# A change to a kernel

A Trainium2 kernel in raw Bass. Each change is traced through the code before it is run; then its result is given, and at the end why.

## The inputs

From the reference program:

~~~python
kernel_name = 'mk_adj_resnorm_d1_adj_512_66fe6e'
_drawn_inputs = setup_inputs
def setup_inputs(seed: int = 0):
    np.random.seed(seed)
    _w = jnp.asarray
    def _rec_inputs():
        import jax
        import jax.numpy as jnp
        _gk = jax.random.key(seed)
        x = 7.22e-05 + 1 * jax.random.normal(jax.random.fold_in(_gk, 1), (128, 128, 512), jnp.float32)
        _a = jax.random.bernoulli(jax.random.fold_in(_gk, 2), 0.03125, (128, 128, 128))
        _a = jnp.logical_or(_a, jnp.swapaxes(_a, -1, -2))
        _a = jnp.logical_or(_a, jnp.eye(128, dtype=bool))
        _af = _a.astype(jnp.float32)
        _af = _af * jax.random.uniform(jax.random.fold_in(_gk, 3), (128, 128, 128), jnp.float32, 0.05, 1)
        adj = _af
        return x, adj
    x, adj = _rec_inputs()
    def _L0_gnn_setup():
        import jax, jax.numpy as jnp
        import numpy as np
        EPS_LN = 1e-05
        def hypergraph_conv(x, adj, W, b):
            N, C, _ = adj.shape
            H = (adj != 0).astype(x.dtype)
            w = adj.reshape(N, -1)[:, :C]
            xw = jnp.einsum('ncd,hd->nch', x, W)
            Dn = jnp.einsum('nce,ne->nc', H, w)
            Dn = jnp.where(Dn > 0, 1.0 / Dn, 0.0)
            Be = H.sum(axis=1)
            Be = jnp.where(Be > 0, 1.0 / Be, 0.0)
            m = Be[:, :, None] * jnp.einsum('nce,nch->neh', H, xw)
            out = Dn[:, :, None] * jnp.einsum('nce,neh->nch', H, m)
            return out + b
        def layer_norm(x, g, b):
            mu = jnp.mean(x, axis=-1, keepdims=True)
            var = jnp.var(x, axis=-1, keepdims=True)
            return (x - mu) * jax.lax.rsqrt(var + EPS_LN) * g + b
        key = jax.random.key(seed)
        ks = jax.random.split(key, 4)
        N, C, Din, Dh, Dout = (16, 1024, 512, 1024, 512)
        x = jax.random.normal(ks[0], (N, C, Din), dtype=jnp.float32)
        adj = jax.random.uniform(ks[1], (N, C, C), dtype=jnp.float32, minval=0.1, maxval=1.0)
        W1 = jax.random.normal(ks[2], (Dh, Din), dtype=jnp.float32) * (1.0 / np.sqrt(Din))
        b1 = jnp.zeros((Dh,), dtype=jnp.float32)
        gamma = jnp.ones((Dh,), dtype=jnp.float32)
        beta = jnp.zeros((Dh,), dtype=jnp.float32)
        W2 = jax.random.normal(ks[3], (Dout, Dh), dtype=jnp.float32) * (1.0 / np.sqrt(Dh))
        b2 = jnp.zeros((Dout,), dtype=jnp.float32)
        return {'x': x, 'adj': adj, 'W1': W1, 'b1': b1, 'gamma': gamma, 'beta': beta, 'W2': W2, 'b2': b2}
    _L0_gnn_all = _L0_gnn_setup()
    _L0_gnn_in = {k: v for k, v in _L0_gnn_all.items() if k in ('W1', 'b1', 'gamma', 'beta', 'W2', 'b2', )}
    del _L0_gnn_all
    return {
        "x": x,
        "adj": adj,
        "L0_gnn_W1": _L0_gnn_in["W1"],
        "L0_gnn_b1": _L0_gnn_in["b1"],
        "L0_gnn_gamma": _L0_gnn_in["gamma"],
        "L0_gnn_beta": _L0_gnn_in["beta"],
        "L0_gnn_W2": _L0_gnn_in["W2"],
        "L0_gnn_b2": _L0_gnn_in["b2"],
    }
def setup_inputs(seed=0):
    import zlib
    import numpy as np
    out = dict(_drawn_inputs(seed))
    spreads = {'L0_gnn_b1': (0.0, 0.1),
     'L0_gnn_gamma': (1.0, 0.2),
     'L0_gnn_beta': (0.0, 0.1),
     'L0_gnn_b2': (0.0, 0.1)}
    factors = {}
    for name, (base, spread) in spreads.items():
        noise = np.random.default_rng([zlib.crc32(name.encode()), seed]).standard_normal(out[name].shape)
        drawn = base * np.exp(spread * noise) if base else spread * noise
        out[name] = jnp.asarray(drawn.astype(out[name].dtype))
    for name, factor in factors.items():
        out[name] = (out[name] * factor).astype(out[name].dtype)
    return out
~~~

## The kernel

This version passes the check below. Lines that stand in the diff are not repeated here, as marked.

~~~python
from contextlib import ExitStack
import concourse.bass as bass
from concourse import mybir
F32 = mybir.dt.float32
F32R = mybir.dt.float32r
ALU = mybir.AluOpType
ACT = mybir.ActivationFunctionType
AX = mybir.AxisListType
P = 128
GB = 4
COLS = GB * P
EPS = 1e-5
TINY = 1.2e-38
def adj_resnorm_kernel(nc, x, adj, w1t, b1, gamma, beta, w2t, b2, out):
    N, C, DI = x.shape
    DH = w1t.shape[1]
    assert C == P and N % GB == 0 and DI == COLS and w2t.shape == (DH, DI)
    NB = N // GB
    DT = DI // P
    HT = DH // P
    MAIN = 3
    assert (HT + GB) % MAIN == 0 and HT >= 8 and DT == 4 and GB == 4
    x_v = x.rearrange("(n g) c d -> n c g d", g=GB)
    adj_v = adj.rearrange("(n g) c e -> n c g e", g=GB)
    w_v = adj[:, 0, :].rearrange("(n g) e -> n g e", g=GB)
    out_v = out.rearrange("(n g) c d -> n c g d", g=GB)
    w1_v = w1t.rearrange("(t p) h -> p t h", p=P)
    w2_v = w2t.rearrange("(t p) d -> p t d", p=P)
    with ExitStack() as ctx:
        def sb(name, shape, dt=F32):
            return ctx.enter_context(nc.sbuf_tensor(name, shape, dt))
        def bank(name):
            return ctx.enter_context(nc.psum_tensor(name, [P, COLS], F32))
        def sem(name):
            return ctx.enter_context(nc.semaphore(name))
        w1h = sb("w1h", [P, DT, DH], F32R)
        w1l = sb("w1l", [P, DT, DH], F32R)
        w2h = sb("w2h", [P, HT, DI], F32R)
# ... lines 39 to 45 stand in the diff
        b2b = sb("b2b", [P, DI])
        wbb = sb("wbb", [P, DI])
        neghalf = sb("neghalf", [P, GB])
        adj_sb = sb("adj_sb", [P, GB, P])
        wrow = sb("wrow", [P, GB, P])
        x_sb = sb("x_sb", [P, GB, DI])
        hw = sb("hw", [P, GB, P])
        dnh = sb("dnh", [P, GB, P])
        ht_sb = sb("ht_sb", [P, GB, P])
        beht = sb("beht", [P, GB, P])
        dnht = sb("dnht", [P, GB, P])
# ... lines 57 to 70 stand in the diff
        yl = sb("yl", [P, 2, DI], F32R)
        resid = sb("resid", [P, GB, DI])
        t_sb = sb("t_sb", [P, GB, DI])
        bns = sb("bns", [P, GB, 6])
        p_main = [bank(f"p_main{i}") for i in range(MAIN)]
        p_at = [bank(f"p_at{i}") for i in range(2)]
# ... lines 77 to 115 stand in the diff
        def _(sp):
            def load_adj(b):
# ... lines 118 to 130 stand in the diff
                load_adj(b)
            def step(b, adj_too, x_too):
                if adj_too:
                    next_adj(b + 2)
                if x_too:
                    sp.wait_ge(at_done, DT * b + DT)
                    sp.wait_ge(resid_ready, GB * b + GB)
                    sp.dma_start(x_sb[:], x_v[b + 1]).then_inc(x_loaded, 16)
# ... lines 139 to 144 stand in the diff
            step(NB - 1, False, False)
            sp.wait_ge(stored, 16 * NB)
        @block.tensor
        def _(pe):
            def transposes(src, dst, done):
# ... lines 150 to 157 stand in the diff
                pe.wait_ge(ht_ready, b + 1)
                transposes(dnh, prep4, dnht_done)
            def prep_g(b):
                pe.wait_ge(beht_ready, b + 1)
                pe.wait_ge(dnht_ready, b + 1)
                for g in range(GB):
                    last = pe.matmul(prep4[:, g], beht[:, g], dnht[:, g], start=True, stop=True)
                last.then_inc(gt_done, 1)
            def aggregate_x(b, dt, first=False):
                if dt == 0:
                    pe.wait_ge(gt_ready, b + 1)
                    pe.wait_ge(x_loaded, 16 * b + 16)
                if not (first and dt < 2):
                    pe.wait_ge(atl_ready, DT * b + dt - 1)
                for g in range(GB):
                    last = pe.matmul(p_at[dt % 2][:, g * P:(g + 1) * P], x_sb[:, g, dt * P:(dt + 1) * P],
                                     gt[:, g], start=True, stop=True)
                last.then_inc(at_done, 1)
            def hidden(b, ht, first):
                if ht < MAIN:
                    if not first:
                        pe.wait_ge(ys_ready, GB * b)
                else:
                    pe.wait_ge(r_ready, HT * b + ht - MAIN + 1)
                acc = p_main[ht % MAIN]
                for dt in range(DT):
                    if ht == 0:
                        pe.wait_ge(ath_ready, DT * b + dt + 1)
                    cols = slice(ht * P, (ht + 1) * P)
                    pe.matmul(acc[:], w1h[:, dt, cols], ath[:, dt], start=dt == 0, stop=False)
                    pe.matmul(acc[:], w1l[:, dt, cols], ath[:, dt], start=False, stop=False)
                    if ht == 0:
                        pe.wait_ge(atl_ready, DT * b + dt + 1)
                    last = pe.matmul(acc[:], w1h[:, dt, cols], atl[:, dt], start=False, stop=dt == DT - 1)
                last.then_inc(z_done, 1)
            def project(b, g):
                step = HT + g
                if g < GB - 1:
                    pe.wait_ge(r_ready, HT * b + step - MAIN + 1)
                else:
                    pe.wait_ge(ys_ready, GB * b + 1)
                acc = p_main[step % MAIN]
                cols = slice(g * P, (g + 1) * P)
                for ht in range(HT):
                    if g == 0:
                        pe.wait_ge(rh_ready, HT * b + ht + 1)
                        pe.wait_ge(rl_ready, HT * b + ht + 1)
                    pe.matmul(acc[:], rh[:, ht, cols], w2h[:, ht], start=ht == 0, stop=False)
                    pe.matmul(acc[:], rh[:, ht, cols], w2l[:, ht], start=False, stop=False)
                    last = pe.matmul(acc[:], rl[:, ht, cols], w2h[:, ht], start=False, stop=ht == HT - 1)
# ... lines 208 to 271 stand in the diff
            def copy_dnht(b):
                act.wait_ge(dnht_done, b + 1)
                act.activation(dnht[:], prep4, ACT.Copy).then_inc(dnht_ready, 1)
            def copy_gt(b):
                act.wait_ge(gt_done, b + 1)
                act.activation(gt[:], prep4, ACT.Copy).then_inc(gt_ready, 1)
# ... lines 278 to 317 stand in the diff
                    if not last_batch:
                        split_at(b + 1, g)
                    act.wait_ge(ys_ready, GB * b + g + 1)
                    act.activation(yh[:, g % 2], ys[:, g % 2], ACT.Copy).then_inc(yh_ready, 1)
            batches(act, body)
        @block.vector
        def _(dve):
            def guarded_reciprocal(s, n0, total, pos, safe, rec, res):
                dve.tensor_scalar(pos, total, 0.0, None, ALU.is_gt).then_inc(s, 1)
                dve.tensor_scalar(safe, total, TINY, None, ALU.max).then_inc(s, 1)
                dve.wait_ge(s, n0 + 2)
                dve.reciprocal(rec, safe).then_inc(s, 1)
                dve.wait_ge(s, n0 + 3)
                dve.tensor_tensor(res, rec, pos, ALU.mult).then_inc(s, 1)
                dve.wait_ge(s, n0 + 4)
            def prep_dn(b, first=False):
                n = DN_STEPS * b
                dve.wait_ge(adj_loaded, 16 * b + 16)
                dve.wait_ge(wrow_loaded, 16 * b + 16)
                dve.scalar_tensor_tensor(hw[:], adj_sb[:], 0.0, wrow[:], ALU.not_equal, ALU.mult).then_inc(dnorm, 1)
                dve.wait_ge(dnorm, n + 1)
                dve.tensor_reduce(dsum, hw[:], AX.X, ALU.add).then_inc(dnorm, 1)
                dve.wait_ge(dnorm, n + 2)
                guarded_reciprocal(dnorm, n + 2, dsum, dpos, dsafe, drec, dn)
                if not first:
                    dve.wait_ge(dnht_done, b)
                for g in range(GB):
                    last = dve.tensor_scalar(dnh[:, g], adj_sb[:, g], 0.0, dn[:, g:g + 1], ALU.not_equal, ALU.mult)
                last.then_inc(dnh_ready, 1)
            def prep_be(b, first=False):
                n = BE_STEPS * b
                dve.wait_ge(adjt_done, b + 1)
                dve.tensor_scalar(ht_sb[:], prep4, 0.0, None, ALU.not_equal).then_inc(ht_ready, 1)
                dve.wait_ge(ht_ready, b + 1)
                dve.tensor_reduce(deg, ht_sb[:], AX.X, ALU.add).then_inc(benorm, 1)
                dve.wait_ge(benorm, n + 1)
                guarded_reciprocal(benorm, n + 1, deg, bpos, bsafe, brec, be)
                if not first:
                    dve.wait_ge(gt_done, b)
                for g in range(GB):
                    last = dve.tensor_scalar(beht[:, g], ht_sb[:, g], be[:, g:g + 1], None, ALU.mult)
                last.then_inc(beht_ready, 1)
            def split_at(b, dt):
                dve.wait_ge(ath_ready, DT * b + dt + 1)
# ... lines 362 to 396 stand in the diff
                dve.scalar_tensor_tensor(resid[:, g], x_sb[:, g], 2.0, b2b[:], ALU.mult, ALU.add)\
                   .then_inc(resid_ready, 1)
# ... lines 399 to 411 stand in the diff
                    dve.wait_ge(rstd1_ready, b + 1)
                dve.wait_ge(y_done, GB * b + g + 1)
                dve.scalar_tensor_tensor(ys[:, g % 2], p_main[(HT + g) % MAIN][:], rstd1[:, g:g + 1], wbb[:],
                                         ALU.mult, ALU.add).then_inc(ys_ready, 1)
            def split_y(b, g):
                dve.wait_ge(yh_ready, GB * b + g + 1)
                dve.tensor_tensor(yl[:, g % 2], ys[:, g % 2], yh[:, g % 2].bitcast(F32), ALU.subtract)\
                   .then_inc(yl_ready, 1)
            def add_residual(b, g, first):
                if g == 0 and not first:
                    dve.wait_ge(stored, 16 * b)
                dve.wait_ge(agg_done, GB * b + g + 1)
                dve.tensor_tensor(t_sb[:, g], p_agg[:], resid[:, g], ALU.add).then_inc(t_ready, 1)
                dve.wait_ge(t_ready, GB * b + g + 1)
                dve.bn_stats(bns[:, g], t_sb[:, g]).then_inc(bns_ready, 1)
            def last_norm(b):
                dve.wait_ge(bns_ready, GB * b + GB)
                n = VAR2_STEPS * b
                mean_even, m2_even, mean_odd, m2_odd = (bns[:, :, i] for i in (1, 2, 4, 5))
                dve.tensor_tensor(mean2, mean_even, mean_odd, ALU.add).then_inc(var2_steps, 1)
                dve.tensor_tensor(diff2, mean_even, mean_odd, ALU.subtract).then_inc(var2_steps, 1)
                dve.tensor_tensor(var2, m2_even, m2_odd, ALU.add).then_inc(var2_steps, 1)
                dve.wait_ge(var2_steps, n + 3)
                dve.tensor_scalar(mean2, mean2, 0.5, None, ALU.mult).then_inc(var2_steps, 1)
                dve.scalar_tensor_tensor(diff2, diff2, 0.25, diff2, ALU.mult, ALU.mult).then_inc(var2_steps, 1)
                dve.tensor_scalar(var2, var2, 1.0 / DI, EPS, ALU.mult, ALU.add).then_inc(var2_steps, 1)
                dve.wait_ge(var2_steps, n + 6)
                dve.tensor_tensor(var2, var2, diff2, ALU.add).then_inc(var2_steps, 1)
                dve.wait_ge(rstd2_ready, b + 1)
                for g in range(GB):
# ... lines 442 to 461 stand in the diff
                    if g == 0 and not last_batch:
# ... lines 463 to 474 stand in the diff
            pool.memset(ident[:], 0.0).then_inc(zeroed_ident, 1)
# ... lines 476 to 497 stand in the diff
    import numpy as np
    import concourse.bacc as bacc
    from concourse.bass_utils import run_bass_kernel_spmd
    def tiles(vector):
        return np.asarray(vector).reshape(-1, P).T
    given = dict(zip(_INS, (x, adj, np.asarray(L0_gnn_W1).T, tiles(L0_gnn_b1), tiles(L0_gnn_gamma),
                            tiles(L0_gnn_beta), np.asarray(L0_gnn_W2).T, L0_gnn_b2)))
    nc = bacc.Bacc("TRN2", target_bir_lowering=False, num_devices=1)
    arrays, args = {}, []
    for name, a in given.items():
        a = np.ascontiguousarray(a)
        arrays[name] = a
        args.append(nc.dram_tensor(name, a.shape, mybir.dt.from_np(a.dtype), kind="ExternalInput").ap())
    args.append(nc.dram_tensor("out", x.shape, F32, kind="ExternalOutput").ap())
    adj_resnorm_kernel(nc, *args)
    r = run_bass_kernel_spmd(nc, [arrays], core_ids=[0])
    return r.results[0]["out"]
~~~

## The check

Each version is built for the chip and then run in the instruction-level simulator with its race detector on. The run must end, and the outputs must be finite and agree with the reference within bounds. A version can fail by a data race, a semaphore race, a deadlock, NaN or inf, wrong values, a read of memory that it has not written, or a refusal by the build. The simulator fills memory that was never written with NaN and refuses most reads of bytes that still belong to an earlier tile.

## Change 1, to the kernel above

~~~diff
--- before.py
+++ after.py
@@ -39,7 +39,6 @@
         w2l = sb("w2l", [P, HT, DI], F32R)
         ident = sb("ident", [P, P])
         ones = sb("ones", [P, P])
-        pick = sb("pick", [P, 2, P])
         b1c = sb("b1c", [P, HT])
         gammac = sb("gammac", [P, HT])
         betac = sb("betac", [P, HT])
@@ -57,14 +56,14 @@
         gt = sb("gt", [P, GB, P])
         gth = sb("gth", [P, GB, P], F32R)
         gtl = sb("gtl", [P, GB, P], F32R)
-        small = sb("small", [P, 18, GB])
+        small = sb("small", [P, 20, GB])
         ath = sb("ath", [P, DT, COLS], F32R)
         atl = sb("atl", [P, DT, COLS], F32R)
-        rr = sb("rr", [P, HT, COLS])
+        RS = 4
+        rr = sb("rr", [P, RS, COLS])
         rh = sb("rh", [P, HT, COLS], F32R)
         rl = sb("rl", [P, HT, COLS], F32R)
-        QS = 4
-        rq = sb("rq", [P, QS, COLS])
+        rq = sb("rq", [P, RS, COLS])
         sums = sb("sums", [P, 2, COLS])
         ys = sb("ys", [P, 2, DI])
         yh = sb("yh", [P, 2, DI], F32R)
@@ -77,39 +76,45 @@
         p_prep, p_agg, p_stat = bank("p_prep"), bank("p_agg"), bank("p_stat")
         prep4 = p_prep[:].rearrange("p (g c) -> p g c", g=GB)
         stat4 = p_stat[:].rearrange("p (g c) -> p g c", g=GB)
+        sums4 = sums[:].rearrange("p i (g c) -> p i g c", g=GB)
         dsum, dpos, dsafe, drec, dn = (small[:, i] for i in range(5))
         deg, bpos, bsafe, brec, be = (small[:, i] for i in range(5, 10))
-        mean1, msq1, var1, rstd1, mean2, diff2, var2, rstd2 = (small[:, i] for i in range(10, 18))
+        mean1, msq1, var1, rstd1, mean2, diff2, var2, rstd2, sum1, sumsq1 = (
+            small[:, i] for i in range(10, 20))
         w1_stage = [resid[:].rearrange("p g d -> p (g d)").rearrange("p (t h) -> p t h", h=DH),
                     t_sb[:].rearrange("p g d -> p (g d)").rearrange("p (t h) -> p t h", h=DH)]
-        w2_stage = rr
+        w2_spare = sb("w2_spare", [P, HT // 2, DI])
+        w2_stage = [w2_spare[:, i] for i in range(HT // 2)] + [t_sb[:, i] for i in range(HT // 2)]
         beta_rep = sums[:].rearrange("p a d -> p (a d)").rearrange("p (t c) -> p t c", c=P)
         gamma_rep = ys[:].rearrange("p a d -> p (a d)").rearrange("p (t c) -> p t c", c=P)
-        consts_loaded, w1_loaded, w2_loaded = sem("consts_loaded"), sem("w1_loaded"), sem("w2_loaded")
+        consts_loaded, w1_loaded, w2_loaded = sem("consts_loaded"), [sem("w1_loaded0"), sem("w1_loaded1")], [sem("w2_loaded0"), sem("w2_loaded1")]
         adj_loaded, wrow_loaded, x_loaded, stored = sem("adj_loaded"), sem("wrow_loaded"), sem("x_loaded"), sem("stored")
         zeroed, zeroed_ident, made = sem("zeroed"), sem("zeroed_ident"), sem("made")
         w1h_ready, w1_ready = sem("w1h_ready"), sem("w1_ready")
         rep_ready, w2sums_done, w2c_ready, w2h_ready, w2_ready = (
             sem(n) for n in ("rep_ready", "w2sums_done", "w2c_ready", "w2h_ready", "w2_ready"))
         adjt_done, dnht_done, gt_done, at_done = sem("adjt_done"), sem("dnht_done"), sem("gt_done"), sem("at_done")
-        z_done, y_done, stats_done, agg_done = sem("z_done"), sem("y_done"), sem("stats_done"), sem("agg_done")
+        z_done, y_done, stats_done, statsq_done, agg_done = (
+            sem(n) for n in ("z_done", "y_done", "stats_done", "statsq_done", "agg_done"))
         rh_ready, r_ready, q_ready = sem("rh_ready"), sem("r_ready"), sem("q_ready")
         dnht_ready, gt_ready, gth_ready, ath_ready, yh_ready = (
             sem(n) for n in ("dnht_ready", "gt_ready", "gth_ready", "ath_ready", "yh_ready"))
         dnorm, dnh_ready, ht_ready, benorm, beht_ready = (
             sem(n) for n in ("dnorm", "dnh_ready", "ht_ready", "benorm", "beht_ready"))
-        gtl_ready, atl_ready, rl_ready, resid_ready = (
-            sem(n) for n in ("gtl_ready", "atl_ready", "rl_ready", "resid_ready"))
+        gtl_ready, atl_ready, rl_ready, sum_steps, resid_ready = (
+            sem(n) for n in ("gtl_ready", "atl_ready", "rl_ready", "sum_steps", "resid_ready"))
         var1_steps, ys_ready, yl_ready, t_ready, bns_ready, var2_steps, norm_ready = (
             sem(n) for n in ("var1_steps", "ys_ready", "yl_ready", "t_ready", "bns_ready", "var2_steps", "norm_ready"))
-        sum_steps, rstd1_ready, rstd2_ready = (
-            sem(n) for n in ("sum_steps", "rstd1_ready", "rstd2_ready"))
+        sumsq_steps, rstd1_ready, rstd2_ready = (
+            sem(n) for n in ("sumsq_steps", "rstd1_ready", "rstd2_ready"))
         block = ctx.enter_context(nc.Block())
-        DN_STEPS, BE_STEPS, VAR1_STEPS, VAR2_STEPS = 6, 5, 5, 7
-        SUM_STEPS = 2 * (HT - 1)
+        DN_STEPS, BE_STEPS, VAR1_STEPS, VAR2_STEPS = 6, 5, 7, 7
+        SUM_STEPS = HT - 1
+        def summed(b, ht):
+            return SUM_STEPS * b + (ht + 1 if ht < 0 else max(ht, 1))
         def batches(eng, body):
             body(0, True, False)
-            with eng.Fori(1, NB - 1) as b:
+            with nc.Fori(1, NB - 1, engines=[eng.engine], hint_back_edge=True) as b:
                 body(b, False, False)
             body(NB - 1, False, True)
         @block.sync
@@ -118,13 +123,13 @@
                 sp.dma_start(adj_sb[:], adj_v[b]).then_inc(adj_loaded, 16)
                 sp.dma_start(wrow[:], w_v[b].partition_broadcast(P)).then_inc(wrow_loaded, 16)
             load_adj(0)
+            for i in range(2):
+                sp.dma_start(w1_stage[i], w1_v[:, 2 * i:2 * i + 2]).then_inc(w1_loaded[i], 16)
             sp.dma_start(x_sb[:], x_v[0]).then_inc(x_loaded, 16)
-            for i in range(2):
-                sp.dma_start(w1_stage[i], w1_v[:, 2 * i:2 * i + 2]).then_inc(w1_loaded, 16)
             for col, vec in ((b1c, b1), (gammac, gamma), (betac, beta)):
                 sp.dma_start(col[:], vec).then_inc(consts_loaded, 16)
             sp.dma_start(b2b[:], b2.partition_broadcast(P)).then_inc(consts_loaded, 16)
-            sp.dma_start(w2_stage[:], w2_v).then_inc(w2_loaded, 16)
+            sp.dma_start(w2_spare[:], w2_v[:, :HT // 2]).then_inc(w2_loaded[0], 16)
             def next_adj(b):
                 sp.wait_ge(dnh_ready, b)
                 sp.wait_ge(adjt_done, b)
@@ -139,6 +144,8 @@
                 sp.wait_ge(norm_ready, b + 1)
                 sp.dma_start(out_v[b], t_sb[:]).then_inc(stored, 16)
             next_adj(1)
+            sp.wait_ge(w1_ready, 1)
+            sp.dma_start(t_sb[:], w2_v[:, HT // 2:]).then_inc(w2_loaded[1], 16)
             with sp.Fori(0, NB - 2) as b:
                 step(b, True, True)
             step(NB - 2, False, True)
@@ -150,8 +157,10 @@
                 for g in range(GB):
                     last = pe.transpose(dst[:, g], src[:, g], ident[:])
                 last.then_inc(done, 1)
-            def prep_adjt(b):
+            def prep_adjt(b, first=False):
                 pe.wait_ge(adj_loaded, 16 * b + 16)
+                if not first:
+                    pe.wait_ge(var1_steps, VAR1_STEPS * (b - 1))
                 transposes(adj_sb, prep4, adjt_done)
             def prep_dnht(b):
                 pe.wait_ge(dnh_ready, b + 1)
@@ -206,66 +215,64 @@
                     pe.matmul(acc[:], rh[:, ht, cols], w2l[:, ht], start=False, stop=False)
                     last = pe.matmul(acc[:], rl[:, ht, cols], w2h[:, ht], start=False, stop=ht == HT - 1)
                 last.then_inc(y_done, 1)
-            def statistics(b):
+            def statistics(b, last_batch):
                 pe.wait_ge(sum_steps, SUM_STEPS * (b + 1))
-                for g in range(GB):
-                    cols = slice(g * P, (g + 1) * P)
-                    pe.matmul(stat4[:, g], sums[:, 0, cols], pick[:, 0], start=True, stop=False)
-                    last = pe.matmul(stat4[:, g], sums[:, 1, cols], pick[:, 1], start=False, stop=True)
-                last.then_inc(stats_done, 1)
+                transposes(sums4[:, 0], stat4, stats_done)
+                if not last_batch:
+                    pe.wait_ge(gt_ready, b + 2)
+                pe.wait_ge(sumsq_steps, SUM_STEPS * (b + 1))
+                transposes(sums4[:, 1], prep4, statsq_done)
             def aggregate_y(b, g, first):
                 if not (first and g == 0):
                     pe.wait_ge(t_ready, GB * b + g)
                 if g == 0:
-                    pe.wait_ge(gth_ready, b + 1)
                     pe.wait_ge(gtl_ready, b + 1)
                 pe.wait_ge(yh_ready, GB * b + g + 1)
                 pe.matmul(p_agg[:], gth[:, g], yh[:, g % 2], start=True, stop=False)
                 pe.matmul(p_agg[:], gtl[:, g], yh[:, g % 2], start=False, stop=False)
                 pe.wait_ge(yl_ready, GB * b + g + 1)
                 pe.matmul(p_agg[:], gth[:, g], yl[:, g % 2], start=False, stop=True).then_inc(agg_done, 1)
-            pe.wait_ge(made, 2)
-            prep_adjt(0)
+            pe.wait_ge(made, 1)
+            prep_adjt(0, True)
             prep_dnht(0)
             prep_g(0)
             for dt in range(DT):
                 aggregate_x(0, dt, True)
-            pe.wait_ge(rep_ready, 2)
-            pe.wait_ge(w2_loaded, 16)
-            for ht in range(HT):
-                pe.matmul(p_agg[:], gamma_rep[:, ht], w2_stage[:, ht], start=ht == 0, stop=ht == HT - 1)
-                last = pe.matmul(p_stat[:], beta_rep[:, ht], w2_stage[:, ht], start=ht == 0, stop=ht == HT - 1)
-            last.then_inc(w2sums_done, 1)
             pe.wait_ge(w1_ready, 1)
+            def weight_sums():
+                pe.wait_ge(rep_ready, 2)
+                for ht in range(HT):
+                    pe.wait_ge(w2_loaded[ht // (HT // 2)], 16)
+                    pe.matmul(p_agg[:], gamma_rep[:, ht], w2_stage[ht], start=ht == 0, stop=ht == HT - 1)
+                    last = pe.matmul(p_stat[:], beta_rep[:, ht], w2_stage[ht], start=ht == 0, stop=ht == HT - 1)
+                last.then_inc(w2sums_done, 1)
             def body(b, first, last_batch):
                 for ht in range(HT):
                     hidden(b, ht, first)
+                    if ht == 0:
+                        if first:
+                            weight_sums()
+                        else:
+                            aggregate_y(b - 1, GB - 1, False)
                     if not last_batch:
                         if ht == 1:
                             prep_adjt(b + 1)
-                        elif ht == 3:
+                        elif ht == 4:
                             prep_dnht(b + 1)
-                        elif ht == 5:
+                        elif ht == 6:
                             prep_g(b + 1)
-                if first:
-                    pe.wait_ge(w2_ready, 1)
-                project(b, 0)
-                statistics(b)
-                if not last_batch:
-                    aggregate_x(b + 1, 0)
-                project(b, 1)
-                aggregate_y(b, 0, first)
-                if not last_batch:
-                    aggregate_x(b + 1, 1)
-                project(b, 2)
-                aggregate_y(b, 1, first)
-                if not last_batch:
-                    aggregate_x(b + 1, 2)
-                project(b, 3)
-                aggregate_y(b, 2, first)
-                if not last_batch:
-                    aggregate_x(b + 1, 3)
-                aggregate_y(b, 3, first)
+                for g in range(GB):
+                    if g == 0 and first:
+                        pe.wait_ge(w2_ready, 1)
+                    project(b, g)
+                    if g == 0:
+                        statistics(b, last_batch)
+                    if not last_batch:
+                        aggregate_x(b + 1, g)
+                    if g > 0:
+                        aggregate_y(b, g - 1, first)
+                if last_batch:
+                    aggregate_y(b, GB - 1, False)
             batches(pe, body)
         @block.scalar
         def _(act):
@@ -278,40 +285,45 @@
             def split_at(b, dt):
                 act.wait_ge(at_done, DT * b + dt + 1)
                 act.activation(ath[:, dt], p_at[dt % 2][:], ACT.Copy).then_inc(ath_ready, 1)
-            act.wait_ge(w1_loaded, 32)
-            for i in range(2):
+            def split_w1(i):
+                act.wait_ge(w1_loaded[i], 16)
                 act.activation(w1h[:, 2 * i:2 * i + 2], w1_stage[i], ACT.Copy).then_inc(w1h_ready, 1)
+            def split_w2(ht):
+                act.wait_ge(w2c_ready, ht + 1)
+                act.activation(w2h[:, ht], w2_stage[ht], ACT.Copy).then_inc(w2h_ready, 1)
+            split_w1(0)
             copy_dnht(0)
+            split_w1(1)
             copy_gt(0)
             for dt in range(DT):
                 split_at(0, dt)
-            for ht in range(HT):
-                act.wait_ge(w2c_ready, ht + 1)
-                act.activation(w2h[:, ht], w2_stage[:, ht], ACT.Copy).then_inc(w2h_ready, 1)
-            act.wait_ge(w2_ready, 1)
             act.wait_ge(consts_loaded, 64)
             def relu(b, ht, first):
                 bias = b1c[:, ht:ht + 1]
                 act.wait_ge(z_done, HT * b + ht + 1)
                 act.activation(rh[:, ht], p_main[ht % MAIN][:], ACT.Relu, bias=bias).then_inc(rh_ready, 1)
-                if not first:
-                    act.wait_ge(rl_ready, HT * (b - 1) + ht + 1)
-                    act.wait_ge(sum_steps, SUM_STEPS * b)
-                act.activation(rr[:, ht], p_main[ht % MAIN][:], ACT.Relu, bias=bias).then_inc(r_ready, 1)
-                if ht >= QS:
-                    act.wait_ge(sum_steps, SUM_STEPS * b + 2 * max(ht - QS, 1))
+                if not (first and ht < RS):
+                    act.wait_ge(rl_ready, HT * b + ht - RS + 1)
+                    act.wait_ge(sum_steps, summed(b, ht - RS))
+                act.activation(rr[:, ht % RS], p_main[ht % MAIN][:], ACT.Relu, bias=bias).then_inc(r_ready, 1)
+                if not (first and ht < RS):
+                    act.wait_ge(sumsq_steps, summed(b, ht - RS))
                 act.wait_ge(r_ready, HT * b + ht + 1)
-                act.activation(rq[:, ht % QS], rr[:, ht], ACT.Square).then_inc(q_ready, 1)
+                act.activation(rq[:, ht % RS], rr[:, ht % RS], ACT.Square).then_inc(q_ready, 1)
             def body(b, first, last_batch):
                 for ht in range(HT):
                     relu(b, ht, first)
-                    if ht == 0:
+                    if ht == 1:
                         act.wait_ge(gt_ready, b + 1)
+                        if not first:
+                            act.wait_ge(agg_done, GB * b)
                         act.activation(gth[:], gt[:], ACT.Copy).then_inc(gth_ready, 1)
+                    if first:
+                        split_w2(ht)
                     if not last_batch:
-                        if ht == 4:
+                        if ht == 5:
                             copy_dnht(b + 1)
-                        elif ht == 6:
+                        elif ht == 7:
                             act.wait_ge(gtl_ready, b + 1)
                             copy_gt(b + 1)
                 for g in range(GB):
@@ -362,35 +374,33 @@
                 dve.tensor_tensor(atl[:, dt], p_at[dt % 2][:], ath[:, dt].bitcast(F32), ALU.subtract)\
                    .then_inc(atl_ready, 1)
             dve.memset(ones[:], 1.0).then_inc(zeroed, 1)
-            dve.memset(pick[:], 0.0).then_inc(zeroed, 1)
             dve.memset(neghalf[:], -0.5).then_inc(zeroed, 1)
-            dve.wait_ge(zeroed, 3)
-            for i in range(2):
-                last = dve.memset(pick[:, i, 64 * i:64 * i + 64], 1.0)
-            last.then_inc(made, 1)
             prep_dn(0, True)
             prep_be(0, True)
-            dve.wait_ge(consts_loaded, 64)
-            for rep, col, scale in ((gamma_rep, gammac, 1.0 / DH), (beta_rep, betac, 1.0)):
-                for ht in range(HT):
-                    last = dve.tensor_scalar(rep[:, ht], ones[:], col[:, ht:ht + 1], scale, ALU.mult, ALU.mult)
-                last.then_inc(rep_ready, 1)
             for i in range(2):
                 dve.wait_ge(w1h_ready, i + 1)
                 last = dve.tensor_tensor(w1l[:, 2 * i:2 * i + 2], w1_stage[i], w1h[:, 2 * i:2 * i + 2].bitcast(F32),
                                          ALU.subtract)
             last.then_inc(w1_ready, 1)
+            dve.wait_ge(zeroed, 1)
+            dve.wait_ge(consts_loaded, 64)
+            for rep, col, scale in ((gamma_rep, gammac, 1.0 / DH), (beta_rep, betac, 1.0)):
+                for ht in range(HT):
+                    last = dve.tensor_scalar(rep[:, ht], ones[:], col[:, ht:ht + 1], scale, ALU.mult, ALU.mult)
+                last.then_inc(rep_ready, 1)
             for dt in range(DT):
                 split_at(0, dt)
-            dve.wait_ge(w2sums_done, 1)
-            dve.tensor_copy(wbb[:], p_stat[:])
-            for ht in range(HT):
-                dve.scalar_tensor_tensor(w2_stage[:, ht], w2_stage[:, ht], gammac[:, ht:ht + 1], p_agg[:],
-                                         ALU.mult, ALU.subtract).then_inc(w2c_ready, 1)
-            for ht in range(HT):
+            def centre_w2():
+                dve.wait_ge(w2sums_done, 1)
+                dve.tensor_copy(wbb[:], p_stat[:])
+                for ht in range(HT):
+                    dve.scalar_tensor_tensor(w2_stage[ht], w2_stage[ht], gammac[:, ht:ht + 1], p_agg[:],
+                                             ALU.mult, ALU.subtract).then_inc(w2c_ready, 1)
+            def split_w2(ht):
                 dve.wait_ge(w2h_ready, ht + 1)
-                last = dve.tensor_tensor(w2l[:, ht], w2_stage[:, ht], w2h[:, ht].bitcast(F32), ALU.subtract)
-            last.then_inc(w2_ready, 1)
+                low = dve.tensor_tensor(w2l[:, ht], w2_stage[ht], w2h[:, ht].bitcast(F32), ALU.subtract)
+                if ht == HT - 1:
+                    low.then_inc(w2_ready, 1)
             def residual(b, g):
                 if g == 0:
                     dve.wait_ge(x_loaded, 16 * b + 16)
@@ -399,13 +409,18 @@
             def first_norm(b):
                 n = VAR1_STEPS * b
                 dve.wait_ge(stats_done, b + 1)
-                dve.tensor_scalar(mean1, stat4[:, :, 0], 1.0 / DH, None, ALU.mult).then_inc(var1_steps, 1)
-                dve.tensor_scalar(var1, stat4[:, :, 64], 1.0 / DH, EPS, ALU.mult, ALU.add).then_inc(var1_steps, 1)
+                dve.tensor_reduce(sum1, stat4, AX.X, ALU.add).then_inc(var1_steps, 1)
+                dve.wait_ge(var1_steps, n + 1)
+                dve.tensor_scalar(mean1, sum1, 1.0 / DH, None, ALU.mult).then_inc(var1_steps, 1)
                 dve.wait_ge(var1_steps, n + 2)
                 dve.tensor_tensor(msq1, mean1, mean1, ALU.mult).then_inc(var1_steps, 1)
-                dve.wait_ge(var1_steps, n + 3)
+                dve.wait_ge(statsq_done, b + 1)
+                dve.tensor_reduce(sumsq1, prep4, AX.X, ALU.add).then_inc(var1_steps, 1)
+                dve.wait_ge(var1_steps, n + 4)
+                dve.tensor_scalar(var1, sumsq1, 1.0 / DH, EPS, ALU.mult, ALU.add).then_inc(var1_steps, 1)
+                dve.wait_ge(var1_steps, n + 5)
                 dve.tensor_tensor(var1, var1, msq1, ALU.subtract).then_inc(var1_steps, 1)
-                dve.wait_ge(var1_steps, n + 4)
+                dve.wait_ge(var1_steps, n + 6)
                 dve.tensor_scalar(var1, var1, EPS, None, ALU.max).then_inc(var1_steps, 1)
             def normalised(b, g):
                 if g == 0:
@@ -442,20 +457,34 @@
                     last = dve.tensor_scalar(t_sb[:, g], t_sb[:, g], mean2[:, g:g + 1], rstd2[:, g:g + 1],
                                              ALU.subtract, ALU.mult)
                 last.then_inc(norm_ready, 1)
+            def add_tile(b, ht):
+                if ht == 1:
+                    dve.tensor_tensor(sums[:, 0], rr[:, 0], rr[:, 1], ALU.add).then_inc(sum_steps, 1)
+                elif ht > 1:
+                    dve.wait_ge(sum_steps, SUM_STEPS * b + ht - 1)
+                    dve.tensor_tensor(sums[:, 0], sums[:, 0], rr[:, ht % RS], ALU.add).then_inc(sum_steps, 1)
             def body(b, first, last_batch):
                 for ht in range(HT):
                     dve.wait_ge(r_ready, HT * b + ht + 1)
-                    dve.tensor_tensor(rl[:, ht], rr[:, ht], rh[:, ht].bitcast(F32), ALU.subtract)\
+                    dve.tensor_tensor(rl[:, ht], rr[:, ht % RS], rh[:, ht].bitcast(F32), ALU.subtract)\
                        .then_inc(rl_ready, 1)
                     if ht == 0:
+                        if first:
+                            centre_w2()
+                        else:
+                            add_residual(b - 1, GB - 1, False)
+                            last_norm(b - 1)
+                        if not last_batch:
+                            prep_dn(b + 1)
+                    add_tile(b, ht)
+                    if first:
+                        split_w2(ht)
+                    if ht < GB:
+                        residual(b, ht)
+                    if ht == 2:
                         dve.wait_ge(gth_ready, b + 1)
                         dve.tensor_tensor(gtl[:], gt[:], gth[:].bitcast(F32), ALU.subtract).then_inc(gtl_ready, 1)
-                    if ht < GB:
-                        residual(b, ht)
-                    if not last_batch:
-                        if ht == 1:
-                            prep_dn(b + 1)
-                        elif ht == 2:
+                        if not last_batch:
                             prep_be(b + 1)
                 first_norm(b)
                 for g in range(GB):
@@ -463,12 +492,13 @@
                         split_at(b + 1, g)
                     normalised(b, g)
                     if g > 0:
-                        add_residual(b, g - 1, first)
                         if not last_batch:
                             split_at(b + 1, g)
+                        add_residual(b, g - 1, first)
                     split_y(b, g)
-                add_residual(b, GB - 1, first)
-                last_norm(b)
+                if last_batch:
+                    add_residual(b, GB - 1, False)
+                    last_norm(b)
             batches(dve, body)
         @block.gpsimd
         def _(pool):
@@ -476,22 +506,23 @@
             pool.wait_ge(zeroed_ident, 1)
             pool.affine_select(out=ident[:], in_=ident[:], compare_op=ALU.not_equal, fill=1.0, base=0,
                                pattern=[[-1, P]], channel_multiplier=1).then_inc(made, 1)
+            def root2(b):
+                pool.wait_ge(var2_steps, VAR2_STEPS * (b + 1))
+                pool.tensor_tensor(rstd2, var2, neghalf[:], ALU.pow).then_inc(rstd2_ready, 1)
             def body(b, first, last_batch):
-                n = SUM_STEPS * b
+                if not first:
+                    root2(b - 1)
                 for ht in range(1, HT):
-                    for i, (src, ready) in enumerate(((rr, r_ready), (rq, q_ready))):
-                        slots = HT if i == 0 else QS
-                        pool.wait_ge(ready, HT * b + ht + 1)
-                        if ht == 1:
-                            pool.tensor_tensor(sums[:, i], src[:, 0], src[:, 1], ALU.add).then_inc(sum_steps, 1)
-                        else:
-                            pool.wait_ge(sum_steps, n + 2 * (ht - 2) + i + 1)
-                            pool.tensor_tensor(sums[:, i], sums[:, i], src[:, ht % slots], ALU.add)\
-                                .then_inc(sum_steps, 1)
+                    pool.wait_ge(q_ready, HT * b + ht + 1)
+                    if ht == 1:
+                        pool.tensor_tensor(sums[:, 1], rq[:, 0], rq[:, 1], ALU.add).then_inc(sumsq_steps, 1)
+                    else:
+                        pool.wait_ge(sumsq_steps, SUM_STEPS * b + ht - 1)
+                        pool.tensor_tensor(sums[:, 1], sums[:, 1], rq[:, ht % RS], ALU.add).then_inc(sumsq_steps, 1)
                 pool.wait_ge(var1_steps, VAR1_STEPS * (b + 1))
                 pool.tensor_tensor(rstd1, var1, neghalf[:], ALU.pow).then_inc(rstd1_ready, 1)
-                pool.wait_ge(var2_steps, VAR2_STEPS * (b + 1))
-                pool.tensor_tensor(rstd2, var2, neghalf[:], ALU.pow).then_inc(rstd2_ready, 1)
+                if last_batch:
+                    root2(b)
             batches(pool, body)
 _INS = ["x", "adj", "w1t", "b1", "gamma", "beta", "w2t", "b2"]
 def kernel(x, adj, L0_gnn_W1, L0_gnn_b1, L0_gnn_gamma, L0_gnn_beta, L0_gnn_W2, L0_gnn_b2):
~~~

### Trace

1. Hunks in order.
 - Buffers: `pick` removed; `small` 18 to 20; `rr` 8 to RS=4 slots; `rq` indexed by RS; `w2_spare` added; `w2_stage` becomes a list over `w2_spare` and `t_sb`.
 - Semaphores: `w1_loaded` and `w2_loaded` become pairs; `statsq_done` and `sumsq_steps` are new; SUM_STEPS=7, VAR1_STEPS=7; `summed` is new; `batches` uses `nc.Fori`.
 - SP: load order, and the second half of w2 into `t_sb` after `w1_ready`.
 - PE: `prep_adjt` gains a wait; `statistics` transposes into `stat4` and `prep4`; `weight_sums` moves into body 0; `aggregate_y` for g=3 moves to the next body.
 - ACT: w1 and w2 splits interleaved, ring waits, gth moved to ht=1.
 - DVE: `pick` set-up removed, `first_norm` by reduces, `add_tile`, tail moved into the next body.
 - Pool: only squares, and `root2` moved.

2. Sizes: HT=8, DT=4, GB=4, NB=32. `rr` loses 8 KiB and `pick` 1 KiB; `w2_spare` adds 8 KiB and `small` 32 bytes. The total shrinks. The unpack of `range(10, 20)` yields ten names for ten values.

3. Do the ring waits match? `sum_steps` rises by one at ht=1..7, so tile k is consumed at step max(k,1). At b=1, ht=0, `summed(1,-4)` = 7-3 = 4, which is tile 4 of batch 0, the old content of slot 0. At ht=3 it is 7, tile 7. At ht=4 it is 7+1, tile 0. At ht=7 it is 10, tile 3. `rl_ready` asks 8b+ht-3, also tile ht-4. The Square reads `rr` on ACT itself, and ACT's own waits on `r_ready` at the tiles in between cover that read. `rq` uses the same formula on `sumsq_steps`. The rings are covered.

4. Can the ring deadlock? ACT at ht=4 needs DVE's add at ht=1 and Pool's first add. In batch b>0 Pool first does `root2(b - 1)`, which needs `last_norm(b - 1)` on DVE at ht=0; that needs `agg_done` 4b. PE issues `aggregate_y(b - 1, 3)` after `hidden(b, 0)`, which needs only `ys_ready` 4b and the splits of x from the preceding body. `hidden(b, 4)` needs `r_ready` 8b+2. No cycle.

5. Aliases in batch 0. `beta_rep` is `sums` and `gamma_rep` is `ys`. PE reads them in `weight_sums`, between `hidden(0,0)` and `hidden(0,1)`. DVE's first `sums[:, 0]` write follows `centre_w2`, which waits `w2sums_done`. Pool's first write of `sums[:, 1]` waits `q_ready` 2, hence `z_done` 2, from a matmul after `weight_sums`. The Trainium skill's tensor engine page says matmuls start and complete in program order, so that write is ordered too.

6. `t_sb` holds w1's second half, then w2's, then results. SP waits `w1_ready`, which follows DVE's subtractions, themselves after `w1h_ready` 2; ACT and DVE are done reading. `add_residual(0,0)` comes after DVE has run all eight `split_w2`, each waiting `w2h_ready`, so ACT's reads are done. PE's reads end at `w2sums_done`. Both halves are waited for by `w2_loaded[ht // 4]`.

7. Start-up order: ACT runs `split_w1(0)`, `copy_dnht(0)`, `split_w1(1)`. DVE finishes `prep_dn(0)` and `prep_be(0)` before waiting `w1h_ready`, so `dnht_done` can come. `made` now has one incrementer, Pool, and PE waits 1. `zeroed` ≥ 1 covers `ones`, the first of two writes on DVE's FIFO. ACT at `split_w2(0)` waits `w2c_ready` 1, from DVE's ht=0; DVE then waits `w2h_ready` 1. This advances tile by tile.

8. `p_prep` has a new tenant. In `statistics(b)` PE waits `gt_ready` b+2, so ACT has read G of b+1 before the square transposes. For the last batch, G of b was waited for in the previous `statistics`, and DVE's reduce of `prep4` for b-1 precedes `ys_ready` 4b, which `hidden` waits for. `prep_adjt(b + 1)` waits `var1_steps` 7b; increments in `first_norm` number 7, so all reads through batch b-1 are over. No bank conflict appears.

9. `first_norm` waits: sum1 is step 1, mean1 step 2 after n+1, msq1 step 3 after n+2, sumsq1 step 4, var1 step 5 after n+4, subtract step 6 after n+5, max step 7 after n+6. Every read of a fresh statistic is behind a wait. Each reduce takes one PSUM input. `transposes(sums4[:, 0], ...)` puts nodes on partitions and hidden lanes on the last axis; reducing X gives full hidden sums, replacing `pick`. Values agree.

10. `sums` reuse: DVE's next write follows `stats_done`; Pool's follows `var1_steps` 7(b+1), which follows `statsq_done`. Closed for both halves.

11. Moved graph preparation: DVE `prep_dn(b+1)` at ht=0, `prep_be(b+1)` at ht=2 needing `adjt_done` from PE ht=1; PE `prep_dnht` at 4 and `prep_g` at 6; ACT `copy_dnht` at 5, `copy_gt` at 7 after `gtl_ready`. Each consumer follows its producer. The removed `gth_ready` wait in `aggregate_y` is implied by `gtl_ready`, since DVE waits `gth_ready` first.

12. The delayed tail: does gth of b overwrite gth of b-1 too early? ACT waits `agg_done` 4b, the end of `aggregate_y(b-1,3)`. gtl follows at DVE ht=2. `p_agg`: `aggregate_y(b,0)` waits `t_ready` 4b, issued at DVE ht=0; the first one lies after `w2_ready`, past `centre_w2`. `resid[:, 3]` is read at ht=0 before `residual(b, 3)`, and DVE's own wait on `t_ready` right behind that read covers it. yh slots: `normalised(g)` follows `add_residual(g-2)`, hence its `agg_done`; for b, g=1 that is the ht=0 call.

13. SP against the tail: step b-1 issues adj b+1 and x b before waiting `norm_ready` b, met in body b at ht=0. Step b then loads x b+1 after `resid_ready` 4b+4, in time for PE's `aggregate_x(b+1,0)` after `project(b,0)`. `add_residual(b,0)` waits `stored` 16b, already issuable. The middle of `next_adj` is left out.

14. Swapped `split_at` and `add_residual` at g>0: PE issues `aggregate_x(b+1,g)` before `aggregate_y(b,g-1)`, and ACT splits before its yh copy, so DVE's new order matches. `aggregate_x(b+1,2)` waits `atl_ready` 4(b+1)+1, the g=0 split. Fine.

15. `nc.Fori(..., engines=[eng.engine], hint_back_edge=True)` is a builder call whose definition is not printed; nothing in the lines contradicts it.

16. Forecast: no fault survived. The riskiest new access is Pool's write of `sums[:, 1]` over `beta_rep`, closed by `pool.wait_ge(q_ready, HT * b + ht + 1)` through `z_done` 2 behind `weight_sums`. A pass is expected.

Verdict before the run: it passes the check (chance of passing: 86 in 100).

### Result

The version passed the check.

## Why change 1 passed

A near version failed with a data race:

~~~text
PsumBankConflict: PSUM bank conflict (core 0): PE WRITE(p_prep) and the earlier Activation READ(p_prep) both use PSUM bank 5, partitions 0-31, and nothing orders them: the earlier instruction is Activation instruction #43 and engine PE is only synchronized with Activation instructions through #42.
Prior Instruction I-1201 : ACT Activation wait:S[gt_done]>=2 out=[dt.float32@gt_set:[[512, 128], [1, 512]]] in=[dt.float32@p_prep_set:[[512, 128], [1, 512]], 0, 1, 0] func=ActivationFunctionType.Copy  update:S[gt_ready]++1
[cut]
~~~

From that version to this one:

~~~diff
--- before.py
+++ after.py
@@ -216,7 +216,9 @@
                     last = pe.matmul(acc[:], rl[:, ht, cols], w2h[:, ht], start=False, stop=ht == HT - 1)
                 last.then_inc(y_done, 1)
-            def statistics(b):
+            def statistics(b, last_batch):
                 pe.wait_ge(sum_steps, SUM_STEPS * (b + 1))
                 transposes(sums4[:, 0], stat4, stats_done)
+                if not last_batch:
+                    pe.wait_ge(gt_ready, b + 2)
                 pe.wait_ge(sumsq_steps, SUM_STEPS * (b + 1))
                 transposes(sums4[:, 1], prep4, statsq_done)
@@ -265,5 +267,5 @@
                     project(b, g)
                     if g == 0:
-                        statistics(b)
+                        statistics(b, last_batch)
                     if not last_batch:
                         aggregate_x(b + 1, g)
@@ -509,4 +511,6 @@
                 pool.tensor_tensor(rstd2, var2, neghalf[:], ALU.pow).then_inc(rstd2_ready, 1)
             def body(b, first, last_batch):
+                if not first:
+                    root2(b - 1)
                 for ht in range(1, HT):
                     pool.wait_ge(q_ready, HT * b + ht + 1)
@@ -516,6 +520,4 @@
                         pool.wait_ge(sumsq_steps, SUM_STEPS * b + ht - 1)
                         pool.tensor_tensor(sums[:, 1], sums[:, 1], rq[:, ht % RS], ALU.add).then_inc(sumsq_steps, 1)
-                    if ht == 2 and not first:
-                        root2(b - 1)
                 pool.wait_ge(var1_steps, VAR1_STEPS * (b + 1))
                 pool.tensor_tensor(rstd1, var1, neghalf[:], ALU.pow).then_inc(rstd1_ready, 1)
~~~

The tightest place is the second use of `p_prep`. `statistics` now writes squares into `prep4` with `transposes(sums4[:, 1], prep4, statsq_done)`, while `copy_gt(b + 1)` reads that bank on ACT at `ht == 7`. The added `pe.wait_ge(gt_ready, b + 2)` orders the read before the write.

The near version waits only for `sumsq_steps`. That proves ACT's last Square is over, but ACT issues `copy_gt` later. Counting ACT's activations from 1, eight precede body 0. Body 0 then has 24 from `relu`, one for gth, eight from `split_w2` and one from `copy_dnht(1)`. So #42 is likely `split_w2(7)`, covered through `w2_ready`, and #43 is `copy_gt(1)`. The printed `S[gt_done]>=2` and `S[gt_ready]++1` name the same copy.

The rule comes from the message, and the Trainium skill's PSUM page agrees: accesses by two engines to one bank and quadrant must be ordered. The earlier kernel wrote its statistics only into `p_stat`; PE's next write to `p_prep` came after `aggregate_x`, which waits for `gt_ready`. In the near version that wait stands just behind the transposes, too late.

The `root2` move has no part in the message; its separate effect is not run.

On a chip. No chip run of this version is shown, and a pass in the simulator leaves that open.

The trace in hindsight. Step 8 decided it: it named the new tenant of `p_prep` and the `gt_ready` b+2 wait, the exact line the near version lacks. Step 13 is wrong where it says that the middle of `next_adj` is left out: its two waits stand in the diff and its `load_adj(b)` in the listing; the ordering that step 13 claims is not affected. The ring counts in step 3 (4, 7, 8, 10), the seven increments in step 9 and the waits in steps 4, 12 and 14 recount correctly. Step 16 called the `sums[:, 1]` alias the riskiest access; it is closed as stated, though the near run broke at `prep4`. Step 15 rested on an unprinted builder call; the pass settles it for the check.

To carry over. When a change gives a PSUM bank a second use within an iteration, check that the new write stands behind a wait that covers the previous tenant's last read on the other engine; a semaphore from an earlier instruction of that engine, or the right wait placed after the write, does not cover it.
